# Edge phase: fetching one tile of every 27th quad row by row through the sync queue instead of the indirect gather, with the sync and vector loops unrolled to support it

A Trainium2 kernel in raw Bass, reviewed for correctness before it was run.

## The reference

~~~python
import numpy as np
import jax
import jax.numpy as jnp
def _softmax(x, axis=-1):
    return jax.nn.softmax(x, axis=axis)
def _gelu(x):
    return jax.nn.gelu(x, approximate=True)
def _silu(x):
    return jax.nn.silu(x)
def _sigmoid(x):
    return jax.nn.sigmoid(x)
def _layernorm(x, axis=-1, eps=1e-05):
    m = jnp.mean(x, axis=axis, keepdims=True)
    v = jnp.var(x, axis=axis, keepdims=True)
    return (x - m) / jnp.sqrt(v + eps)
def _scatter_add(tgt, idx, src, axis=0):
    return tgt.at[idx].add(src)
def _segment_sum(src, seg, n):
    return jax.ops.segment_sum(src, seg, n)
kernel_name = 'mk_gnn_resnorm_d1_gnn_r8_23a17b'
def setup_inputs(seed: int=0):
    np.random.seed(seed)
    _w = jnp.asarray
    def _rec_inputs():
        import jax
        import jax.numpy as jnp
        _gk = jax.random.key(seed)
        x = -0.000202 + 1 * jax.random.normal(jax.random.fold_in(_gk, 1), (12500, 160), jnp.float32)
        src = jax.random.randint(jax.random.fold_in(_gk, 2), (400000,), 0, 12500, jnp.int32)
        dst = jax.random.randint(jax.random.fold_in(_gk, 3), (400000,), 0, 12500, jnp.int32)
        _o = jnp.argsort(dst, stable=True)
        src = src[_o]
        dst = dst[_o]
        edge_attr_4 = 0.0012443 + 1.0001 * jax.random.normal(jax.random.fold_in(_gk, 12), (400000, 4), jnp.float32)
        edge_attr_64 = 0.000127647 + 1.00004 * jax.random.normal(jax.random.fold_in(_gk, 13), (400000, 64), jnp.float32)
        node_vec1 = jax.random.uniform(jax.random.fold_in(_gk, 14), (12500, 1), jnp.float32, 0.0, 1)
        return (x, src, dst, edge_attr_4, edge_attr_64, node_vec1)
    x, src, dst, edge_attr_4, edge_attr_64, node_vec1 = _rec_inputs()
    def _L0_gnn_setup():
        import jax, jax.numpy as jnp
        import numpy as np
        N, E = (5000, 80000)
        S_IN, V_IN = (64, 32)
        S_MID, V_MID = (96, 128)
        S_OUT, V_OUT = (96, 32)
        R = 64
        FC_HID = 64
        W_NUMEL = 64 + 64 + 32 + 32 + 32
        NUM_NEIGHBORS = 16.0
        def _inv(d):
            return 1.0 / jnp.sqrt(jnp.float32(d))
        def _forward(node_features, node_attr, edge_attr, edge_scalars, lin1_ws, lin1_wv, fc_w1, fc_w2, sc_ws, sc_wv, lin2_ws, lin2_wv, edge_src, edge_dst):
            n = node_features.shape[0]
            s = node_features[:, :S_IN]
            v = node_features[:, S_IN:].reshape(n, V_IN, 3)
            a = node_attr
            sc_s = s @ sc_ws * a * _inv(S_IN)
            sc_v = jnp.einsum('nci,cd->ndi', v, sc_wv) * a[:, :, None] * _inv(V_IN)
            h_s = s @ lin1_ws * a * _inv(S_IN)
            h_v = jnp.einsum('nci,cd->ndi', v, lin1_wv) * a[:, :, None] * _inv(V_IN)
            hid = jax.nn.silu(edge_scalars @ fc_w1 * _inv(R))
            w = hid @ fc_w2 * _inv(FC_HID)
            w1, w2, w3, w4, w5 = jnp.split(w, [64, 128, 160, 192], axis=-1)
            es = h_s[edge_src]
            ev = h_v[edge_src]
            e0 = edge_attr[:, :1]
            e1 = edge_attr[:, 1:4]
            m_s1 = w1 * es * e0
            m_s2 = w4 * jnp.einsum('eci,ei->ec', ev, e1) * _inv(3)
            m_v1 = (w2 * es)[:, :, None] * e1[:, None, :]
            m_v2 = w3[:, :, None] * ev * e0[:, :, None]
            m_v3 = w5[:, :, None] * jnp.cross(ev, e1[:, None, :]) * _inv(2)
            mid_s = jnp.concatenate([m_s1, m_s2], axis=-1)
            mid_v = jnp.concatenate([m_v1, m_v2, m_v3], axis=1)
            inv_nn = 1.0 / jnp.sqrt(jnp.float32(NUM_NEIGHBORS))
            agg_s = jax.ops.segment_sum(mid_s, edge_dst, num_segments=n) * inv_nn
            agg_v = jax.ops.segment_sum(mid_v, edge_dst, num_segments=n) * inv_nn
            o_s = agg_s @ lin2_ws * a * _inv(S_MID)
            o_v = jnp.einsum('nci,cd->ndi', agg_v, lin2_wv) * a[:, :, None] * _inv(V_MID)
            pre_s = sc_s + o_s
            pre_v = sc_v + o_v
            scalars = jax.nn.silu(pre_s[:, :64])
            gates = jax.nn.sigmoid(pre_s[:, 64:96])
            gated = gates[:, :, None] * pre_v
            return jnp.concatenate([scalars, gated.reshape(n, 3 * V_OUT)], axis=-1)
        key = jax.random.key(seed)
        ks = jax.random.split(key, 13)
        return {'node_features': jax.random.normal(ks[0], (N, S_IN + 3 * V_IN), jnp.float32), 'node_attr': jnp.ones((N, 1), jnp.float32), 'edge_src': jax.random.randint(ks[1], (E,), 0, N), 'edge_dst': jax.random.randint(ks[2], (E,), 0, N), 'edge_attr': jax.random.normal(ks[3], (E, 4), jnp.float32), 'edge_scalars': jax.random.normal(ks[4], (E, R), jnp.float32), 'lin1_ws': jax.random.normal(ks[5], (S_IN, S_IN), jnp.float32), 'lin1_wv': jax.random.normal(ks[6], (V_IN, V_IN), jnp.float32), 'fc_w1': jax.random.normal(ks[7], (R, FC_HID), jnp.float32), 'fc_w2': jax.random.normal(ks[8], (FC_HID, W_NUMEL), jnp.float32), 'sc_ws': jax.random.normal(ks[9], (S_IN, S_OUT), jnp.float32), 'sc_wv': jax.random.normal(ks[10], (V_IN, V_OUT), jnp.float32), 'lin2_ws': jax.random.normal(ks[11], (S_MID, S_OUT), jnp.float32), 'lin2_wv': jax.random.normal(ks[12], (V_MID, V_OUT), jnp.float32)}
    _L0_gnn_all = _L0_gnn_setup()
    _L0_gnn_in = {k: v for k, v in _L0_gnn_all.items() if k in ('lin1_ws', 'lin1_wv', 'fc_w1', 'fc_w2', 'sc_ws', 'sc_wv', 'lin2_ws', 'lin2_wv')}
    del _L0_gnn_all
    return {'x': x, 'src': src, 'dst': dst, 'edge_attr_4': edge_attr_4, 'edge_attr_64': edge_attr_64, 'node_vec1': node_vec1, 'L0_gnn_lin1_ws': _L0_gnn_in['lin1_ws'], 'L0_gnn_lin1_wv': _L0_gnn_in['lin1_wv'], 'L0_gnn_fc_w1': _L0_gnn_in['fc_w1'], 'L0_gnn_fc_w2': _L0_gnn_in['fc_w2'], 'L0_gnn_sc_ws': _L0_gnn_in['sc_ws'], 'L0_gnn_sc_wv': _L0_gnn_in['sc_wv'], 'L0_gnn_lin2_ws': _L0_gnn_in['lin2_ws'], 'L0_gnn_lin2_wv': _L0_gnn_in['lin2_wv']}
def reference(x, src, dst, edge_attr_4, edge_attr_64, node_vec1, L0_gnn_lin1_ws, L0_gnn_lin1_wv, L0_gnn_fc_w1, L0_gnn_fc_w2, L0_gnn_sc_ws, L0_gnn_sc_wv, L0_gnn_lin2_ws, L0_gnn_lin2_wv):
    import jax
    import jax.numpy as jnp
    def _L0_gnn_ref(node_features, node_attr, edge_src, edge_dst, edge_attr, edge_scalars, lin1_ws, lin1_wv, fc_w1, fc_w2, sc_ws, sc_wv, lin2_ws, lin2_wv):
        import jax, jax.numpy as jnp
        import numpy as np
        N, E = (5000, 80000)
        S_IN, V_IN = (64, 32)
        S_MID, V_MID = (96, 128)
        S_OUT, V_OUT = (96, 32)
        R = 64
        FC_HID = 64
        W_NUMEL = 64 + 64 + 32 + 32 + 32
        NUM_NEIGHBORS = 16.0
        def _inv(d):
            return 1.0 / jnp.sqrt(jnp.float32(d))
        def _forward(node_features, node_attr, edge_attr, edge_scalars, lin1_ws, lin1_wv, fc_w1, fc_w2, sc_ws, sc_wv, lin2_ws, lin2_wv, edge_src, edge_dst):
            n = node_features.shape[0]
            s = node_features[:, :S_IN]
            v = node_features[:, S_IN:].reshape(n, V_IN, 3)
            a = node_attr
            sc_s = s @ sc_ws * a * _inv(S_IN)
            sc_v = jnp.einsum('nci,cd->ndi', v, sc_wv) * a[:, :, None] * _inv(V_IN)
            h_s = s @ lin1_ws * a * _inv(S_IN)
            h_v = jnp.einsum('nci,cd->ndi', v, lin1_wv) * a[:, :, None] * _inv(V_IN)
            hid = jax.nn.silu(edge_scalars @ fc_w1 * _inv(R))
            w = hid @ fc_w2 * _inv(FC_HID)
            w1, w2, w3, w4, w5 = jnp.split(w, [64, 128, 160, 192], axis=-1)
            es = h_s[edge_src]
            ev = h_v[edge_src]
            e0 = edge_attr[:, :1]
            e1 = edge_attr[:, 1:4]
            m_s1 = w1 * es * e0
            m_s2 = w4 * jnp.einsum('eci,ei->ec', ev, e1) * _inv(3)
            m_v1 = (w2 * es)[:, :, None] * e1[:, None, :]
            m_v2 = w3[:, :, None] * ev * e0[:, :, None]
            m_v3 = w5[:, :, None] * jnp.cross(ev, e1[:, None, :]) * _inv(2)
            mid_s = jnp.concatenate([m_s1, m_s2], axis=-1)
            mid_v = jnp.concatenate([m_v1, m_v2, m_v3], axis=1)
            inv_nn = 1.0 / jnp.sqrt(jnp.float32(NUM_NEIGHBORS))
            agg_s = jax.ops.segment_sum(mid_s, edge_dst, num_segments=n) * inv_nn
            agg_v = jax.ops.segment_sum(mid_v, edge_dst, num_segments=n) * inv_nn
            o_s = agg_s @ lin2_ws * a * _inv(S_MID)
            o_v = jnp.einsum('nci,cd->ndi', agg_v, lin2_wv) * a[:, :, None] * _inv(V_MID)
            pre_s = sc_s + o_s
            pre_v = sc_v + o_v
            scalars = jax.nn.silu(pre_s[:, :64])
            gates = jax.nn.sigmoid(pre_s[:, 64:96])
            gated = gates[:, :, None] * pre_v
            return jnp.concatenate([scalars, gated.reshape(n, 3 * V_OUT)], axis=-1)
        return _forward(node_features, node_attr, edge_attr, edge_scalars, lin1_ws, lin1_wv, fc_w1, fc_w2, sc_ws, sc_wv, lin2_ws, lin2_wv, edge_src, edge_dst)
    x = _layernorm(x + _L0_gnn_ref(x, node_vec1, src, dst, edge_attr_4, edge_attr_64, L0_gnn_lin1_ws, L0_gnn_lin1_wv, L0_gnn_fc_w1, L0_gnn_fc_w2, L0_gnn_sc_ws, L0_gnn_sc_wv, L0_gnn_lin2_ws, L0_gnn_lin2_wv), axis=-1)
    return x
_drawn_inputs = setup_inputs
def setup_inputs(seed=0):
    import zlib
    import numpy as np
    out = dict(_drawn_inputs(seed))
    spreads = {}
    factors = {}
    for name, (base, spread) in spreads.items():
        noise = np.random.default_rng([zlib.crc32(name.encode()), seed]).standard_normal(out[name].shape)
        drawn = base * np.exp(spread * noise) if base else spread * noise
        out[name] = jnp.asarray(drawn.astype(out[name].dtype))
    for name, factor in factors.items():
        out[name] = (out[name] * factor).astype(out[name].dtype)
    return out
~~~

## The kernel before

This version passed the check below.

Parts that the change does not touch are left out, as marked.

~~~python
from contextlib import ExitStack
import numpy as np
import concourse.bass as bass
from concourse import mybir
F32 = mybir.dt.float32
I32 = mybir.dt.int32
ALU = mybir.AluOpType
ACT = mybir.ActivationFunctionType
AX = mybir.AxisListType
ds = bass.ds
P = 128
N, E = 12500, 400000
S, V, HID = 64, 32, 64
F = S + 3 * V
SO = S + V
WN = 2 * S + 3 * V
PW = 14 * V
K4 = 4
AW = F
TW = AW - P
EPS = 1e-5
TILES = 3128
EP = TILES * P
QT = 4
QUADS = TILES // QT
W = 32
W8 = 8
CHECKS = 9
RING = 8
ROUNDS = QUADS // RING
REST = QUADS - ROUNDS * RING
GROUP = 2
QE = QT * P
CH = QE // 2
E4_ROUNDS = 12
E4_FIRST = E4_ROUNDS * RING * QT
E4_PIECES = 8
E4_PIECE = (TILES - E4_FIRST) // E4_PIECES
assert E4_FIRST + E4_PIECES * E4_PIECE == TILES and REST % 2 == 0
NBLK = (N + P - 1) // P
LASTN = N - (NBLK - 1) * P
CB = 4
AGG_ROWS = 99 * P
SPARE = N + W
W_ORDER = [(64, 64), (192, 32), (160, 32), (128, 32), (0, 64)]
B5X, B4Z, B2A, B5Y, B2B, B4X, B5Z, B4Y, B3X, B1A = 0, 1, 2, 3, 4, 5, 6, 8, 9, 12
PICK = [(B3X, 1), (B2A, 1), (B5X, 2), (B5X, 1)]
CHUNKS = K4 * F // P
C_W = HID ** -0.5 * 16.0 ** -0.5
C_S = C_W * SO ** -0.5
C_V = C_W * P ** -0.5
def lin2_rows():
    rows = []
    for k in range(K4):
        first, step = PICK[k]
        for j in range(5):
            block, a = first + step * j, k - 1
            if block in (B1A, B1A + 1):
                rows.append((block - B1A, None, C_S))
            elif block in (B4X, B4Y, B4Z):
                assert (B4X, B4Y, B4Z)[a] == block
                rows.append((2, None, C_S * 3 ** -0.5))
            elif block in (B2A, B2B):
                rows.append((int(block == B2B), a, C_V))
            elif block in range(B3X, B3X + 3):
                rows.append((2, block - B3X, C_V))
            else:
                c = (B5X, B5Y, B5Z).index(block)
                i = 3 - a - c
                rows.append((3, i, C_V * 2 ** -0.5 * (1 if (c - i) % 3 == 1 else -1)))
    return rows
class Shared:
    pass
def picked(prod, k):
    first, step = PICK[k]
    if step == 1:
        return prod[:, V * first:V * (first + 5)]
    return prod[:, V * first:V * (first + 5 * step)].rearrange("p (b s c) -> p b s c", s=step, c=V)[:, :, 0, :]
def setup_block(nc, io, m):
    with ExitStack() as ctx:
        def sb(name, shape, dt=F32):
            return ctx.enter_context(nc.sbuf_tensor(name, shape, dt))
        def sem(name):
            return ctx.enter_context(nc.semaphore(name))
        SLOTS = 4
# ... lines 86 to 88 left out
        arow = sb("arow", [NBLK, P])
        iot = sb("iot", [P, P], I32)
        iotf = sb("iotf", [P, P])
        iotk = sb("iotk", [P, K4], I32)
        iotp = sb("iotp", [1, 2, P], I32)
        rowp = sb("rowp", [1, 2, P])
        place = sb("place", [P, 2])
        far = sb("far", [P, K4])
        dist = sb("dist", [P, W])
        iotw = sb("iotw", [P, W], I32)
        ones = sb("ones", [P, P])
        l1v = sb("l1v", [P, V])
# ... lines 101 to 115 left out
        psh = [ctx.enter_context(nc.psum_tensor(f"psh{i}", [P, 2, 512], F32)) for i in range(2)]
        psp = ctx.enter_context(nc.psum_tensor("psp", [P, 512], F32))
        psa = ctx.enter_context(nc.psum_tensor("psa", [P, 512], F32))
        psf = ctx.enter_context(nc.psum_tensor("psf", [P, 512], F32))
# ... lines 120 to 162 left out
        def _(sp):
# ... lines 164 to 169 left out
            def load_x(c, chunk, width):
                sp.dma_start(xa[:, c, 0:width], io["xT"][0:P, ds(chunk * (CB * P), width)]).then_inc(s_xin[c], 16)
                sp.dma_start(xz[:, c, :], io["xzT"][:, ds(chunk * P, P)]).then_inc(s_xin[c], 16)
            for c in range(SLOTS):
                load_x(c, c, CB * P)
            sp.dma_start(m.dst[:], io["dstT"]).then_inc(s_dst, 16)
            sp.dma_start(tbase[:], io["tile_base"].to_broadcast([P, TILES])).then_inc(s_dst, 16)
            with sp.Fori(1, rounds) as i:
                for c in range(SLOTS):
# ... lines 179 to 183 left out
            sp.dma_start(m.e4[:, 0:E4_FIRST, :], io["e4T"][:, 0:E4_FIRST, :]).then_inc(s_edge, 16)
            sp.dma_start(m.src[:], io["srcT"]).then_inc(s_edge, 16)
            for c in range(SLOTS):
                sp.wait_ge(s_hout[c], 16 * (rounds + (2 if c == 0 else 0)))
            sp.wait_ge(s_edge, 32)
        @block.gpsimd
        def _(pool):
# ... lines 191 to 194 left out
            nc.gpsimd.iota(iotw[:], pattern=[[1, W]], base=0, channel_multiplier=0).then_inc(s_iota, 1)
            nc.gpsimd.iota(iotr[:], pattern=[[P, ROUNDS - 1]], base=P, channel_multiplier=0).then_inc(s_iota, 1)
            nc.gpsimd.iota(m.spare[:], pattern=[[1, 1]], base=SPARE, channel_multiplier=1).then_inc(s_iota, 1)
        @block.vector
# ... lines 199 to 292 left out
        def _(pe):
# ... lines 294 to 314 left out
            for c in range(SLOTS):
                chunk(c, 0, [P] * CB, 32, c >= 2)
            with pe.Fori(1, rounds) as i:
                for c in range(SLOTS):
                    chunk(c, i, [P] * CB, 32 * (i + 1), True)
# ... lines 320 to 323 left out
        def _(act):
            for dst, src in loads:
                act.dma_start(dst, src).then_inc(s_w, 16)
            act.wait_ge(s_fc, 1)
            for dst, src in late:
                act.dma_start(dst, src).then_inc(s_w, 16)
            act.wait_ge(s_a, 1)
            def chunk(c, i, first):
                if not first:
                    act.wait_ge(s_hout[c], 16 * i)
                at = SLOTS * i + c
                for b in range(CB):
                    if b % 2 == 0:
                        act.wait_ge(s_hps, CB * at + b + 2)
                        act.sem_inc(s_tick, 1)
                    nc.scalar.activation(hrow[:, c, b, :], psh[c % 2][:, b // 2, F * (b % 2):F * (b % 2) + F], ACT.Copy,
                                         scale=m.a[:, ds(at * CB + b, 1)]).then_inc(s_hcp, 1)
                act.wait_ge(s_hcp, CB * (at + 1))
                act.dma_start(m.h[ds(at * (CB * P), CB * P), :].rearrange("(b p) f -> p b f", p=P),
                              hrow[:, c, :, :]).then_inc(s_hout[c], 16)
            for c in range(SLOTS):
                chunk(c, 0, True)
            with act.Fori(1, rounds) as i:
                for c in range(SLOTS):
                    chunk(c, i, False)
            act.wait_ge(s_hout[0], 16 * rounds)
            done = CB * chunks
            for b, width in enumerate([P, LASTN]):
                act.wait_ge(s_hps, done + 2)
                nc.scalar.activation(hrow[0:width, 0, b, :], psh[0][0:width, 0, F * b:F * b + F], ACT.Copy,
                                     scale=m.a[0:width, done + b:done + b + 1]).then_inc(s_hcp, 1)
            act.wait_ge(s_hcp, done + 2)
            act.dma_start(m.h[done * P:done * P + P, :], hrow[:, 0, 0, :]).then_inc(s_hout[0], 16)
            act.dma_start(m.h[done * P + P:N, :], hrow[0:LASTN, 0, 1, :]).then_inc(s_hout[0], 16)
def edge_block(nc, io, m):
    with ExitStack() as ctx:
        def sb(name, shape, dt=F32):
            return ctx.enter_context(nc.sbuf_tensor(name, shape, dt))
        def sem(name):
            return ctx.enter_context(nc.semaphore(name))
        es = sb("es", [P, 2 * CH])
        hid = sb("hid", [P, 2 * CH])
        idx = sb("idx", [P, 1], I32)
        rows = sb("rows", [P, RING * QT, F])
        prod = sb("prod", [P, 2, QT, PW])
        hot = sb("hot", [P, 2, 2 * QT, W8])
        sel = sb("sel", [P, 2, QT, K4, W8])
        tsum = sb("tsum", [P, 2, PW])
        shifts = sb("shifts", [P, 2, 2, K4, W])
        aggsb = sb("aggsb", [P, 2, AW])
        ag = sb("nag", [P, K4 * AW])
        xr = sb("nxr", [P, F])
        xs = sb("nxs", [S, P])
        xv = sb("nxv", [3 * V, P])
        turned = sb("turned", [P, CHUNKS, P])
        act_s = sb("act_s", [P, S])
        tanh_g = sb("tanh_g", [P, V])
        vec_s = sb("vec_s", [P, 3 * V])
        gate = sb("gate", [P, V])
        y = sb("y", [P, F])
        yn = sb("yn", [P, F])
        stats = sb("stats", [P, 6])
        aggr = sb("aggr", [P, 2])
        rstd = sb("rstd", [P, 1])
        dstrow = sb("dstrow", [P, P], I32)
        same = sb("same", [P, P])
        before = sb("before", [P, P])
        nbefore = sb("nbefore", [P, 2])
        rowf = sb("rowf", [P, 2])
        row = sb("row", [P, 1], I32)
        gsel = sb("gsel", [P, K4, P])
        gsum = sb("gsum", [P, K4 * AW])
        psw = [ctx.enter_context(nc.psum_tensor(f"psw{b}", [P, QT, 256], F32)) for b in range(2)]
        psx = ctx.enter_context(nc.psum_tensor("psx", [P, 2 * CH], F32))
        pst = [ctx.enter_context(nc.psum_tensor(f"pst_e{b}", [P, 512], F32)) for b in range(2)]
        psg = ctx.enter_context(nc.psum_tensor("psg", [P, 512], F32))
        e4_loaded = sem("e4_loaded")
        es_loaded = sem("es_loaded")
        hid_summed = sem("hid_summed")
        hid_ready = sem("hid_ready")
        w_ready = sem("w_ready")
        loads_seen = sem("loads_seen")
        rows_loaded = [sem(f"rows_loaded{u}") for u in range(RING)]
        hot_ready = sem("hot_ready")
        prod_ready = sem("prod_ready")
        shifts_ready = sem("shifts_ready")
        tiles_summed = sem("tiles_summed")
        tsum_copied = sem("tsum_copied")
        quad_summed = sem("quad_summed")
        agg_copied = sem("agg_copied")
        agg_stored = [sem(f"agg_stored{b}") for b in range(2)]
        n_in = [sem(f"n_in{c}") for c in range(3)]
        n_turned = sem("n_turned")
        n_freed = sem("n_freed")
        n_lin = sem("n_lin")
        n_gate = sem("n_gate")
        n_mul = sem("n_mul")
        n_res = sem("n_res")
        n_stats = sem("n_stats")
        n_aggr = sem("n_aggr")
        n_var = sem("n_var")
        n_std = sem("n_std")
# ... lines 426 to 446 left out
        def weigh(out, w, vec, blocks, frm, axes, n):
            out = out[:, :, V * blocks[0]:V * blocks[0] + 3 * V * len(blocks)] if len(blocks) > 1 and blocks[1] - blocks[0] == 3 \
                else out[:, :, V * blocks[0]:V * blocks[0] + V * len(blocks)]
            if len(blocks) > 1 and blocks[1] - blocks[0] == 3:
                out = out.rearrange("p t (i s c) -> p t i s c", s=3, c=V)[:, :, :, 0, :]
            else:
                out = out.rearrange("p t (i c) -> p t i c", c=V)
            w_part = w[:, :, frm:frm + V].unsqueeze(2).to_broadcast([P, n, len(blocks), V])
            ev = vec[:, :, S + V * axes.start:S + V * axes.stop].rearrange("p t (i c) -> p t i c", c=V)
            return nc.vector.tensor_tensor(out, w_part, ev, ALU.mult)
        def all_products(out, w, vec, n):
            weigh(out, w, vec, (B5X, B5Y, B5Z), S, range(0, 3), n)
# ... lines 459 to 463 left out
            nc.vector.tensor_tensor(w2, w[:, :, 0:S].rearrange(halves, c=V), vec[:, :, 0:S].rearrange(halves, c=V), ALU.mult)
            return nc.vector.tensor_tensor(out[:, :, V * B1A:V * B1A + S], w[:, :, S + 3 * V:WN], vec[:, :, 0:S], ALU.mult)
        main_bufs = (ag[:], xr[:], xs[:], xv[:])
        def spare_bufs(v):
            flat = rows[:, 16 * v:16 * v + K4, :].rearrange("p k f -> p (k f)")
            return flat, rows[:, 16 * v + 4, :], rows[0:S, 16 * v + 5, 0:P], rows[0:3 * V, 16 * v + 6, 0:P]
        @block.sync
        def _(sp):
            miss = sp.value_load(m.misses[0:1, 0:1], min_val=0, max_val=CHECKS * P)
            def quad(q, i, b, free):
                at = sp.value_load(m.base[0:1, ds(q, 1)], min_val=0, max_val=N - 1)
                sp.wait_ge(agg_copied, q + 1)
                sp.sem_inc(loads_seen, 1)
                if b:
                    sp.wait_ge(agg_stored[0], 16 * (i + 1))
                elif free:
                    sp.wait_ge(agg_stored[1], 16 * i)
                sp.sem_inc(loads_seen, 1)
                sp.dma_start(m.agg[ds(at, W), :].rearrange("n (k c) -> k n c", k=K4),
                             aggsb[:, b, :]).then_inc(agg_stored[b], 16)
            def node_load(k, width, bufs, c, free):
                if free:
                    sp.wait_ge(n_res, k)
                sp.sem_inc(loads_seen, 1)
                nodes, r = ds(k * P, width), slice(0, width)
                sp.dma_start(bufs[0][r, :], m.agg[nodes, :]).then_inc(n_in[c], 16)
                sp.dma_start(bufs[1][r, :], io["x"][nodes, :]).then_inc(n_in[c], 16)
                sp.dma_start(bufs[2][:, r], io["xT"][0:S, nodes]).then_inc(n_in[c], 16)
                sp.dma_start(bufs[3][:, r], io["xT"][S:F, nodes]).then_inc(n_in[c], 16)
            def node_store(k, width):
                sp.wait_ge(n_norm, k + 1)
                sp.sem_inc(loads_seen, 1)
                sp.dma_start(io["out"][ds(k * P, width), :], yn[0:width, :]).then_inc(n_out, 16)
            def round_of(R, quads, first, loading, storing):
                for u in range(quads):
                    quad(R * RING + u, R * (RING // 2) + u // 2, u % 2, not first or u >= 2)
                    if loading and u == 1:
                        node_load(R - 2, P, main_bufs, 0, storing)
                    if storing and u == RING - 1:
                        node_store(R - 3, P)
            with sp.If(miss == 0):
                round_of(0, RING, True, False, False)
                round_of(1, RING, False, False, False)
                round_of(2, RING, False, True, False)
                with sp.Fori(3, ROUNDS) as R:
                    round_of(R, RING, False, True, True)
                round_of(ROUNDS, REST, False, True, True)
                for b in range(2):
                    sp.wait_ge(agg_stored[b], 16 * (QUADS // 2))
                node_load(NBLK - 2, P, spare_bufs(0), 1, False)
                node_load(NBLK - 1, LASTN, spare_bufs(1), 2, False)
                for k in range(ROUNDS - 3, NBLK):
                    node_store(k, P if k < NBLK - 1 else LASTN)
                sp.wait_ge(n_out, 16 * NBLK)
            with sp.Else():
                sp.wait_ge(g_zero, 1)
                with sp.Fori(0, AGG_ROWS // P) as b:
                    sp.dma_start(m.agg[ds(b * P, P), :], gsum[:]).then_inc(g_cleared, 16)
                sp.wait_ge(g_cleared, 16 * (AGG_ROWS // P))
                def tile(q, u, first):
                    if not first:
                        sp.wait_ge(g_added, 16 * (QT * q + u))
                        sp.sem_inc(loads_seen, 1)
                    h = S * (u % 2)
                    sp.dma_start(es[0:S, 0:P], io["esP"][h:h + S, ds(q * CH + P * (u // 2), P)]).then_inc(g_es, 16)
                    sp.dma_start(dstrow[:], io["dst"][ds(QT * q + u, 1), :].to_broadcast([P, P])).then_inc(g_dst, 16)
                for u in range(QT):
                    tile(0, u, u == 0)
                with sp.Fori(1, QUADS) as q:
                    for u in range(QT):
                        tile(q, u, False)
                sp.wait_ge(g_added, 16 * TILES)
                node_load(0, P, main_bufs, 0, False)
                with sp.Fori(1, NBLK - 1) as k:
                    node_store(k - 1, P)
                    node_load(k, P, main_bufs, 0, True)
                node_store(NBLK - 2, P)
                node_load(NBLK - 1, LASTN, main_bufs, 0, True)
                node_store(NBLK - 1, LASTN)
                sp.wait_ge(n_out, 16 * NBLK)
        @block.gpsimd
        def _(pool):
            miss = pool.value_load(m.misses[0:1, 0:1], min_val=0, max_val=CHECKS * P)
            def gather(q, j, summed):
                u = q % RING
                if summed:
                    pool.wait_ge(tiles_summed, summed)
                t = q * QT + j
                nc.gpsimd.indirect_dma_start(
                    out=rows[:, u * QT + j, :], out_offset=None, in_=m.h,
                    in_offset=bass.IndirectOffsetOnAxis(ap=m.src[:, t:t + 1], axis=0)).then_inc(rows_loaded[u], 16)
            with pool.If(miss == 0):
                for q in range(QUADS):
                    for j in range(QT):
                        gather(q, j, max(0, q - 2) if j == 0 and q % GROUP == 0 and q >= GROUP else 0)
            with pool.Else():
                with pool.Fori(0, TILES) as t:
                    pool.wait_ge(g_idx, t + 1)
                    pool.sem_inc(g_seen, 1)
                    nc.gpsimd.indirect_dma_start(
                        out=rows[:, 0, :], out_offset=None, in_=m.h,
                        in_offset=bass.IndirectOffsetOnAxis(ap=idx[:, 0:1], axis=0)).then_inc(g_rows, 16)
                    pool.wait_ge(g_copy, t + 1)
                    pool.sem_inc(g_seen, 1)
                    nc.gpsimd.indirect_dma_start(
                        out=m.agg, out_offset=bass.IndirectOffsetOnAxis(ap=row[:, 0:1], axis=0),
                        in_=gsum[:], in_offset=None, compute_op=ALU.add).then_inc(g_added, 16)
        @block.scalar
        def _(act):
            miss = act.value_load(m.misses[0:1, 0:1], min_val=0, max_val=CHECKS * P)
            def load(r):
                act.dma_start(es[:], io["esP"][:, ds(r * (2 * CH), 2 * CH)]).then_inc(es_loaded, 16)
            def activate(r, free, following):
                act.wait_ge(hid_summed, r + 1)
# ... lines 578 to 580 left out
                if following:
                    load(r + 1)
            def copy_out(q, i, b, free):
                act.wait_ge(quad_summed, q + 1)
# ... lines 585 to 593 left out
            def node_copy(k, width):
                act.wait_ge(n_turned, 2 * k + 1)
                src = psx[:, 0:4 * P].rearrange("p (c n) -> p c n", c=4)[:, :, 0:width]
                nc.scalar.activation(turned[:, 0:4, 0:width], src, ACT.Copy).then_inc(n_freed, 1)
            def node_copy_last(k, width):
                act.wait_ge(n_turned, 2 * k + 2)
                nc.scalar.activation(turned[:, 4, 0:width], psx[:, 0:width], ACT.Copy).then_inc(n_freed, 1)
            def node_gates(k, width):
                r, col = slice(0, width), ds(k, 1)
                act.wait_ge(n_lin, k + 1)
                act.sem_inc(n_tick, 1)
# ... lines 605 to 627 left out
            with act.If(miss == 0):
# ... lines 629 to 635 left out
                round_of(2, RING, False, True, False)
                with act.Fori(3, ROUNDS) as R:
                    round_of(R, RING, False, True, True)
                round_of(ROUNDS, REST, False, True, True)
                copy_out(QUADS - 1, QUADS // 2 - 1, 1, True)
                node_copy_last(ROUNDS - 2, P)
                node_gates(ROUNDS - 2, P)
                node_std(ROUNDS - 3, P)
                node_std(ROUNDS - 2, P)
                for k in (NBLK - 2, NBLK - 1):
                    width = P if k < NBLK - 1 else LASTN
                    node_copy(k, width)
                    node_copy_last(k, width)
                    node_gates(k, width)
                    node_std(k, width)
            with act.Else():
                for q in range(E4_PIECES):
                    tiles = slice(E4_FIRST + q * E4_PIECE, E4_FIRST + (q + 1) * E4_PIECE)
                    act.dma_start(m.e4[:, tiles, :], io["e4T"][:, tiles, :]).then_inc(e4_loaded, 16)
                with act.Fori(0, TILES) as t:
                    act.wait_ge(g_hid, t + 1)
                    nc.scalar.activation(hid[0:S, 0:P], psx[0:S, 0:P], ACT.Silu,
                                         scale=HID ** -0.5).then_inc(g_act, 1)
                    act.wait_ge(g_sum, t + 1)
                    for h, bank in enumerate(pst):
                        ins = nc.scalar.activation(gsum[:, 2 * AW * h:2 * AW * h + 2 * AW], bank[:, 0:2 * AW], ACT.Copy)
                    ins.then_inc(g_copy, 1)
                def node_all(k, width):
# ... lines 664 to 666 left out
                    node_std(k, width)
                with act.Fori(0, NBLK - 1) as k:
                    node_all(k, P)
                node_all(NBLK - 1, LASTN)
        @block.vector
        def _(dve):
            miss = dve.value_load(m.misses[0:1, 0:1], min_val=0, max_val=CHECKS * P)
            def window_hits(I, u):
                tiles = ds((I * RING + u) * QT, 2 * QT)
                nc.vector.tensor_tensor(
                    hot[:, u // 2 % 2, :, :], m.win[:, 0:W8].unsqueeze(1).to_broadcast([P, 2 * QT, W8]),
                    m.local[:, tiles].unsqueeze(2).to_broadcast([P, 2 * QT, W8]), ALU.is_equal).then_inc(hot_ready, 1)
            def products(I, u, first):
                q = I * RING + u
                b = u % 2
                if not first:
                    dve.wait_ge(tiles_summed, q - 1)
                if b == 0:
                    window_hits(I, u)
                if b == 0:
                    dve.wait_ge(hot_ready, RING // 2 * I + u // 2 + 1)
                nc.vector.tensor_tensor(
                    sel[:, b, :, :, :], hot[:, u // 2 % 2, QT * b:QT * b + QT, :].unsqueeze(2).to_broadcast([P, QT, K4, W8]),
                    m.e4[:, ds(q * QT, QT), :].unsqueeze(3).to_broadcast([P, QT, K4, W8]), ALU.mult)
                dve.wait_ge(w_ready, q + 1)
                dve.wait_ge(rows_loaded[u], 16 * QT * (I + 1))
                vec = rows[:, QT * u:QT * u + QT, :]
                all_products(prod[:, b, :, :], psw[b], vec, QT).then_inc(prod_ready, 1)
                if not first:
                    dve.wait_ge(quad_summed, q - 1)
                nc.vector.tensor_tensor(
                    shifts[:, b, :, :, :].rearrange("p h k n -> p h (k n)"),
                    m.shift[:].rearrange("p k n -> p (k n)").unsqueeze(1).to_broadcast([P, 2, P]),
                    m.off[:, ds(q, 1), :].rearrange("p o h -> p (o h)").unsqueeze(2).to_broadcast([P, 2, P]),
                    ALU.is_equal).then_inc(shifts_ready, 1)
            def node_residual(k, width, x_rows, following):
                r = slice(0, width)
                vec = y[r, S:F].rearrange("p (d i) -> p d i", i=3)
                dve.wait_ge(n_freed, 3 * k + 3)
                if following:
                    dve.wait_ge(n_norm, k)
                nc.vector.tensor_scalar(gate[r, :], tanh_g[r, :], 0.5, 0.5, ALU.mult, ALU.add).then_inc(n_gate, 1)
                nc.vector.tensor_tensor(y[r, 0:S], act_s[r, :], x_rows[r, 0:S], ALU.add)
                dve.wait_ge(n_gate, k + 1)
# ... lines 711 to 738 left out
                node_variance(k, width)
                node_normalise(k, width, stored)
            def round_of(R, quads, first, finishing, stored):
                for u in range(quads):
                    products(R, u, first and u < 2)
                    if finishing and u == 2:
                        node_residual(R - 3, P, xr, stored)
                    if finishing and u == 3:
                        node_stats(R - 3, P)
                    if finishing and u == 4:
                        node_moments(R - 3, P)
                    if finishing and u == 5:
                        node_variance(R - 3, P)
                    if finishing and u == 7:
                        node_normalise(R - 3, P, stored)
            with dve.If(miss == 0):
                nc.vector.memset(prod[:, :, :, V * 7:V * 8], 0.0)
                round_of(0, RING, True, False, False)
                with dve.Fori(1, 3) as I:
                    round_of(I, RING, False, False, False)
                round_of(3, RING, False, True, False)
                with dve.Fori(4, E4_ROUNDS) as I:
                    round_of(I, RING, False, True, True)
                dve.wait_ge(e4_loaded, 16 * E4_PIECES)
                with dve.Fori(E4_ROUNDS, ROUNDS) as I:
                    round_of(I, RING, False, True, True)
                round_of(ROUNDS, REST, False, True, True)
                node_normalise(ROUNDS - 3, P, True)
                node_all(ROUNDS - 2, P, xr, True)
                node_all(NBLK - 2, P, spare_bufs(0)[1], True)
                node_all(NBLK - 1, LASTN, spare_bufs(1)[1], True)
            with dve.Else():
                nc.vector.memset(gsum[:], 0.0).then_inc(g_zero, 1)
                dve.wait_ge(e4_loaded, 16 * E4_PIECES)
                STEPS = 6
                with dve.Fori(0, TILES) as t:
                    step = [0]
                    def then(ins):
                        ins.then_inc(g_step, 1)
                        step[0] += 1
                        dve.wait_ge(g_step, t * STEPS + step[0])
                    dve.wait_ge(g_es, 16 * (t + 1))
                    dve.wait_ge(g_dst, 16 * (t + 1))
                    nc.vector.tensor_tensor(same[:], dstrow[:], m.dst[:, ds(t, 1)].to_broadcast([P, P]), ALU.is_equal).then_inc(g_step, 1)
                    step[0] += 1
                    nc.vector.tensor_copy(idx[:, 0:1], m.src[:, ds(t, 1)]).then_inc(g_idx, 1)
                    dve.wait_ge(g_step, t * STEPS + step[0])
                    then(nc.vector.tensor_tensor(before[:], same[:], m.earlier[:], ALU.mult))
                    then(nc.vector.tensor_reduce(nbefore[:, 0:1], before[:], AX.X, ALU.max))
                    then(nc.vector.tensor_tensor(rowf[:, 0:1], m.spare[:], m.dst[:, ds(t, 1)], ALU.subtract))
                    then(nc.vector.tensor_tensor(rowf[:, 1:2], rowf[:, 0:1], nbefore[:, 0:1], ALU.mult))
                    then(nc.vector.tensor_tensor(row[:], rowf[:, 1:2], m.dst[:, ds(t, 1)], ALU.add))
                    for k in range(K4):
                        nc.vector.tensor_tensor(gsel[:, k, :], same[:], m.e4[:, ds(t, 1), k].to_broadcast([P, P]), ALU.mult)
                    dve.wait_ge(g_w, t + 1)
                    dve.wait_ge(g_rows, 16 * (t + 1))
                    one, w, vec = prod[:, 0, 0:1, :], psw[0][:, 0:1, :], rows[:, 0:1, :]
                    all_products(one, w, vec, 1).then_inc(g_prod, 1)
                node_all(0, P, xr, False)
                with dve.Fori(1, NBLK - 1) as k:
                    node_all(k, P, xr, True)
                node_all(NBLK - 1, LASTN, xr, True)
        @block.tensor
        def _(pe):
            miss = pe.value_load(m.misses[0:1, 0:1], min_val=0, max_val=CHECKS * P)
            def hidden(r):
                pe.wait_ge(es_loaded, 16 * (r + 1))
                nc.tensor.matmul(psx[:], m.fc1[:], es[:], start=True, stop=True).then_inc(hid_summed, 1)
            def weights(r, b):
                if b == 0:
                    pe.wait_ge(hid_ready, r + 1)
                for c in range(2):
                    both = psw[b][:, 2 * c:2 * c + 2, :].rearrange("p t w -> p (t w)")
                    at = CH * b + P * c
                    ins = nc.tensor.matmul(both[:, 0:256 + WN], hid[:, at:at + P], m.fc2[:], start=True, stop=True)
                ins.then_inc(w_ready, 1)
            def sum_tiles(q, b):
                pe.wait_ge(prod_ready, q + 1)
                for j in range(QT):
                    ins = nc.tensor.matmul(pst[b][W * j:W * j + W, 0:PW], sel[:, b, j, :, :], prod[:, b, j, :],
# ... lines 819 to 846 left out
            def round_of(R, quads, first, turning, gating):
                rest = quads < RING
                for u in range(quads):
# ... lines 850 to 852 left out
                    if b == 0 and not (rest and u == quads - 2):
                        if gating and u in (0, 2):
                            pe.wait_ge(n_freed, 3 * R - (6 if u else 7))
                        if turning and u == 6:
                            pe.wait_ge(n_freed, 3 * R - 5)
# ... lines 858 to 885 left out
            with pe.Else():
                with pe.Fori(0, QUADS) as q:
                    for u in range(QT):
# ... lines 889 to 894 left out
                        for k in range(K4):
                            at = AW * (k % 2)
                            ins = nc.tensor.matmul(pst[k // 2][:, at:at + AW], gsel[:, k, :], picked(prod[:, 0, 0, :], k),
                                                   start=True, stop=True, skip_group_check=True)
                        ins.then_inc(g_sum, 1)
# ... lines 900 to 905 left out
                node_all(0, P, False)
                with pe.Fori(1, NBLK - 1) as k:
                    node_all(k, P, True)
                node_all(NBLK - 1, LASTN, True)
def build(nc, io):
    with ExitStack() as ctx:
        def sb(name, shape, dt=F32):
            return ctx.enter_context(nc.sbuf_tensor(name, shape, dt))
        m = Shared()
        m.h = nc.dram_tensor("h_table", (N, F), F32).ap()
        m.agg = nc.dram_tensor("agg_table", (AGG_ROWS, K4 * AW), F32).ap()
        m.src = sb("src_cols", [P, TILES], I32)
        m.dst = sb("dst_cols", [P, TILES], I32)
        m.local = sb("dst_in_window", [P, TILES])
        m.e4 = sb("e4_cols", [P, TILES, K4])
        m.base = sb("window_base", [1, QUADS], I32)
        m.off = sb("tile_offset", [P, QUADS, 2])
        m.misses = sb("misses", [1, 1], I32)
        m.a = sb("a_cols", [P, NBLK])
        m.ahalf = sb("a_half", [P, NBLK])
# ... lines 926 to 928 left out
        m.shift = sb("shift", [P, K4, W])
        m.spare = sb("spare", [P, 1], I32)
        m.fc1 = sb("fc1", [P, P])
        m.fc2 = sb("fc2", [P, 256 + WN])
        m.mscs = sb("mscs", [S, SO])
        m.mscv = sb("mscv", [3 * V, 3 * V])
        m.w5 = sb("w5", [P, CHUNKS, 2 * SO])
        setup_block(nc, io, m)
        edge_block(nc, io, m)
def kernel(x, src, dst, edge_attr_4, edge_attr_64, node_vec1, L0_gnn_lin1_ws, L0_gnn_lin1_wv, L0_gnn_fc_w1,
           L0_gnn_fc_w2, L0_gnn_sc_ws, L0_gnn_sc_wv, L0_gnn_lin2_ws, L0_gnn_lin2_wv):
    import concourse.bacc as bacc
    from concourse.bass_utils import run_bass_kernel_spmd
    x, src, dst = np.asarray(x), np.asarray(src), np.asarray(dst)
    e4, es = np.asarray(edge_attr_4), np.asarray(edge_attr_64)
    def padded(x, row):
        return np.concatenate([x, np.repeat(row, EP - E, axis=0)])
    src, dst = padded(src, src[-1:]), padded(dst, dst[-1:])
    e4, es = padded(e4, np.zeros_like(e4[:1])), padded(es, np.zeros_like(es[:1]))
    xT = np.concatenate([x[:, :S].T, x[:, S:].reshape(N, V, 3).transpose(2, 1, 0).reshape(3 * V, N)])
    chunks = -(-NBLK // CB)
    xz = np.concatenate([xT[P:F], np.zeros((V, chunks * CB * P - N), xT.dtype)], axis=1)
    arrays = {
        "x": x, "xT": xT, "xzT": xz.reshape(V, chunks, CB, P).transpose(2, 0, 1, 3).reshape(CB * V, chunks * P),
        "srcT": src.reshape(TILES, P).T, "dstT": dst.reshape(TILES, P).T, "dst": dst.reshape(TILES, P),
        "tile_base": dst.reshape(TILES, P)[:, 0:1].T,
        "e4T": e4.reshape(TILES, P, K4).transpose(1, 0, 2),
        "esP": es.reshape(QUADS, 2, 2, P, S).transpose(2, 4, 0, 1, 3).reshape(2 * S, QUADS * CH),
        "node_vec": node_vec1, "lin1_ws": L0_gnn_lin1_ws, "lin1_wv": L0_gnn_lin1_wv, "fc_w1": L0_gnn_fc_w1,
        "fc_w2": L0_gnn_fc_w2, "sc_ws": L0_gnn_sc_ws, "sc_wv": L0_gnn_sc_wv, "lin2_ws": L0_gnn_lin2_ws,
        "lin2_wv": L0_gnn_lin2_wv,
    }
    nc = bacc.Bacc("TRN2", target_bir_lowering=False, num_devices=1)
    io, launch = {}, {}
    for name, a in arrays.items():
        a = np.ascontiguousarray(a)
        launch[f"in_{name}"] = a
        io[name] = nc.dram_tensor(f"in_{name}", a.shape, mybir.dt.from_np(a.dtype), kind="ExternalInput").ap()
    io["out"] = nc.dram_tensor("out", (N, F), F32, kind="ExternalOutput").ap()
    build(nc, io)
    return run_bass_kernel_spmd(nc, [launch], core_ids=[0]).results[0]["out"]
~~~

## The change

The indirect gathers that GpSimd issues limit the edge phase, so the change moves a small share of them to the sync engine. For 27 chosen quads, the fourth tile's 128 source indices are loaded into registers and each row of `h_table` is copied by its own DMA into a staging tile, five rows a turn. The finished tile is then placed in the `rows` ring by one SBUF-to-SBUF DMA, five quads before it is needed. GpSimd skips that gather, and the vector engine waits for three gathers plus the placement, with its counts worked out in Python now that its rounds are unrolled.

~~~diff
--- before.py
+++ after.py
@@ -45,8 +45,18 @@
 W_ORDER = [(64, 64), (192, 32), (160, 32), (128, 32), (0, 64)]
 B5X, B4Z, B2A, B5Y, B2B, B4X, B5Z, B4Y, B3X, B1A = 0, 1, 2, 3, 4, 5, 6, 8, 9, 12
 PICK = [(B3X, 1), (B2A, 1), (B5X, 2), (B5X, 1)]
 CHUNKS = K4 * F // P
+ROWS_A_TURN = 5
+LOADED = 16
+FETCH_TURNS = -(-P // ROWS_A_TURN)
+FETCH_EVERY = FETCH_TURNS + 1
+FETCH_FIRST = 2 * RING
+FETCH_AHEAD = 5
+FETCHED = {q: n for n, q in enumerate(range(FETCH_FIRST + FETCH_TURNS + FETCH_AHEAD, QUADS - RING, FETCH_EVERY))}
+FETCH_TILE = QT - 1
+def gathers_before(q):
+    return sum(QT - (p in FETCHED) for p in range(q % RING, q + 1, RING))
 C_W = HID ** -0.5 * 16.0 ** -0.5
 C_S = C_W * SO ** -0.5
 C_V = C_W * P ** -0.5
 def lin2_rows():
@@ -364,8 +374,10 @@
         es = sb("es", [P, 2 * CH])
         hid = sb("hid", [P, 2 * CH])
         idx = sb("idx", [P, 1], I32)
         rows = sb("rows", [P, RING * QT, F])
+        picks = sb("picks", [1, 2, P], I32)
+        fetched = sb("fetched", [P, 2, F])
         prod = sb("prod", [P, 2, QT, PW])
         hot = sb("hot", [P, 2, 2 * QT, W8])
         sel = sb("sel", [P, 2, QT, K4, W8])
         tsum = sb("tsum", [P, 2, PW])
@@ -403,8 +415,11 @@
         hid_ready = sem("hid_ready")
         w_ready = sem("w_ready")
         loads_seen = sem("loads_seen")
         rows_loaded = [sem(f"rows_loaded{u}") for u in range(RING)]
+        picks_loaded = [sem(f"picks_loaded{b}") for b in range(2)]
+        rows_fetched = [sem(f"rows_fetched{b}") for b in range(2)]
+        fetch_placed = sem("fetch_placed")
         hot_ready = sem("hot_ready")
         prod_ready = sem("prod_ready")
         shifts_ready = sem("shifts_ready")
         tiles_summed = sem("tiles_summed")
@@ -480,8 +495,36 @@
                     sp.wait_ge(agg_stored[1], 16 * i)
                 sp.sem_inc(loads_seen, 1)
                 sp.dma_start(m.agg[ds(at, W), :].rearrange("n (k c) -> k n c", k=K4),
                              aggsb[:, b, :]).then_inc(agg_stored[b], 16)
+            pick = [sp.alloc_register(f"pick{i}") for i in range(LOADED)]
+            def fetch_turn(turn):
+                n, part = divmod(turn - FETCH_FIRST, FETCH_EVERY)
+                if turn < FETCH_FIRST or n >= len(FETCHED):
+                    return
+                b = n % 2
+                quad_of = FETCH_FIRST + FETCH_TURNS + FETCH_AHEAD + n * FETCH_EVERY
+                if part == 0:
+                    if n >= 2:
+                        sp.wait_ge(fetch_placed, 16 * (n - 1))
+                    t = quad_of * QT + FETCH_TILE
+                    if n == 0:
+                        sp.dma_start(picks[:, b, :], io["src"][t:t + 1, :]).then_inc(picks_loaded[b], 16)
+                    if n + 1 < len(FETCHED):
+                        t += FETCH_EVERY * QT
+                        sp.dma_start(picks[:, 1 - b, :], io["src"][t:t + 1, :]).then_inc(picks_loaded[1 - b], 16)
+                    sp.wait_ge(picks_loaded[b], 16 * (n // 2 + 1))
+                if part < FETCH_TURNS:
+                    for p in range(part * ROWS_A_TURN, min(P, (part + 1) * ROWS_A_TURN)):
+                        if p % LOADED == 0:
+                            sp.load(pick, picks[:, b, p:p + LOADED])
+                        at = sp.snap(pick[p % LOADED], min_val=0, max_val=N - 1)
+                        sp.dma_start(fetched[p:p + 1, b, :], m.h[ds(at, 1), :]).then_inc(rows_fetched[b], 16)
+                else:
+                    u = quad_of % RING
+                    sp.wait_ge(rows_fetched[b], 16 * P * (n // 2 + 1))
+                    sp.wait_ge(prod_ready, quad_of - RING + 1)
+                    sp.dma_start(rows[:, u * QT + FETCH_TILE, :], fetched[:, b, :]).then_inc(fetch_placed, 16)
             def node_load(k, width, bufs, c, free):
                 if free:
                     sp.wait_ge(n_res, k)
                 sp.sem_inc(loads_seen, 1)
@@ -496,17 +539,18 @@
                 sp.dma_start(io["out"][ds(k * P, width), :], yn[0:width, :]).then_inc(n_out, 16)
             def round_of(R, quads, first, loading, storing):
                 for u in range(quads):
                     quad(R * RING + u, R * (RING // 2) + u // 2, u % 2, not first or u >= 2)
+                    fetch_turn(R * RING + u)
                     if loading and u == 1:
                         node_load(R - 2, P, main_bufs, 0, storing)
                     if storing and u == RING - 1:
                         node_store(R - 3, P)
             with sp.If(miss == 0):
                 round_of(0, RING, True, False, False)
                 round_of(1, RING, False, False, False)
                 round_of(2, RING, False, True, False)
-                with sp.Fori(3, ROUNDS) as R:
+                for R in range(3, ROUNDS):
                     round_of(R, RING, False, True, True)
                 round_of(ROUNDS, REST, False, True, True)
                 for b in range(2):
                     sp.wait_ge(agg_stored[b], 16 * (QUADS // 2))
@@ -554,8 +598,10 @@
                     in_offset=bass.IndirectOffsetOnAxis(ap=m.src[:, t:t + 1], axis=0)).then_inc(rows_loaded[u], 16)
             with pool.If(miss == 0):
                 for q in range(QUADS):
                     for j in range(QT):
+                        if q in FETCHED and j == FETCH_TILE:
+                            continue
                         gather(q, j, max(0, q - 2) if j == 0 and q % GROUP == 0 and q >= GROUP else 0)
             with pool.Else():
                 with pool.Fori(0, TILES) as t:
                     pool.wait_ge(g_idx, t + 1)
@@ -688,9 +734,11 @@
                 nc.vector.tensor_tensor(
                     sel[:, b, :, :, :], hot[:, u // 2 % 2, QT * b:QT * b + QT, :].unsqueeze(2).to_broadcast([P, QT, K4, W8]),
                     m.e4[:, ds(q * QT, QT), :].unsqueeze(3).to_broadcast([P, QT, K4, W8]), ALU.mult)
                 dve.wait_ge(w_ready, q + 1)
-                dve.wait_ge(rows_loaded[u], 16 * QT * (I + 1))
+                dve.wait_ge(rows_loaded[u], 16 * gathers_before(q))
+                if q in FETCHED:
+                    dve.wait_ge(fetch_placed, 16 * (FETCHED[q] + 1))
                 vec = rows[:, QT * u:QT * u + QT, :]
                 all_products(prod[:, b, :, :], psw[b], vec, QT).then_inc(prod_ready, 1)
                 if not first:
                     dve.wait_ge(quad_summed, q - 1)
@@ -753,15 +801,15 @@
                         node_normalise(R - 3, P, stored)
             with dve.If(miss == 0):
                 nc.vector.memset(prod[:, :, :, V * 7:V * 8], 0.0)
                 round_of(0, RING, True, False, False)
-                with dve.Fori(1, 3) as I:
+                for I in range(1, 3):
                     round_of(I, RING, False, False, False)
                 round_of(3, RING, False, True, False)
-                with dve.Fori(4, E4_ROUNDS) as I:
+                for I in range(4, E4_ROUNDS):
                     round_of(I, RING, False, True, True)
                 dve.wait_ge(e4_loaded, 16 * E4_PIECES)
-                with dve.Fori(E4_ROUNDS, ROUNDS) as I:
+                for I in range(E4_ROUNDS, ROUNDS):
                     round_of(I, RING, False, True, True)
                 round_of(ROUNDS, REST, False, True, True)
                 node_normalise(ROUNDS - 3, P, True)
                 node_all(ROUNDS - 2, P, xr, True)
@@ -949,9 +997,9 @@
     chunks = -(-NBLK // CB)
     xz = np.concatenate([xT[P:F], np.zeros((V, chunks * CB * P - N), xT.dtype)], axis=1)
     arrays = {
         "x": x, "xT": xT, "xzT": xz.reshape(V, chunks, CB, P).transpose(2, 0, 1, 3).reshape(CB * V, chunks * P),
-        "srcT": src.reshape(TILES, P).T, "dstT": dst.reshape(TILES, P).T, "dst": dst.reshape(TILES, P),
+        "srcT": src.reshape(TILES, P).T, "dstT": dst.reshape(TILES, P).T, "dst": dst.reshape(TILES, P), "src": src.reshape(TILES, P),
         "tile_base": dst.reshape(TILES, P)[:, 0:1].T,
         "e4T": e4.reshape(TILES, P, K4).transpose(1, 0, 2),
         "esP": es.reshape(QUADS, 2, 2, P, S).transpose(2, 4, 0, 1, 3).reshape(2 * S, QUADS * CH),
         "node_vec": node_vec1, "lin1_ws": L0_gnn_lin1_ws, "lin1_wv": L0_gnn_lin1_wv, "fc_w1": L0_gnn_fc_w1,
~~~

## The check

The check is the build for the chip, then a run in the instruction-level simulator with its race detector on. The run must end, and the outputs must be finite and agree with the reference within bounds. The ways it can end:

A. it passes
B. a data race: two accesses to the same memory (SBUF, PSUM or DRAM) that nothing orders, a PSUM bank conflict among them
C. a semaphore race: a wait that different increments can meet, or an increment or clear that is not ordered with a wait and can change what the wait sees
D. deadlock or hang: instructions wait on each other for ever, whether the build finds the cycle, the simulator stops, or the run times out
E. NaN or inf turns up in an output or on the way
F. wrong values: finite, but they differ from the reference by more than the check allows
G. a read of memory that was never written or still holds another tile's data, or an access out of bounds
H. the build refuses the kernel: no space, an operand or instruction that the hardware rules do not allow, or a check of the builder such as low-precision accumulation
I. the chip stops the program with an error

## The review, before the run

**Schedule.** `FETCH_TURNS` is 26 and `FETCH_EVERY` is 27. `FETCHED` is `range(47, 774, 27)`: 27 quads, from 47 to 749. Fetch n starts at sync turn 16+27n and places at turn 42+27n, which is `quad_of - 5`. The last placement is at turn 744. Later turns give n ≥ 27 and return. Every quad that GpSimd skips is therefore placed.

**`rows` slot.** Placement writes `rows[:, u * QT + FETCH_TILE, :]` after `sp.wait_ge(prod_ready, quad_of - RING + 1)`. That covers the slot's last reader, products of quad_of−8, and through it the older gather. The reader waits `fetch_placed >= 16 * (FETCHED[q] + 1)`. The next writer, the gather for quad_of+8, waits for `tiles_summed` of at least quad_of+5, long after that reader. The three remaining gathers write other tiles of the slot. The pool's own wait sits on `j == 0`, which is never skipped.

**`rows_loaded` counts.** `gathers_before(q)` sums 4, or 3 for a fetched quad, over q, q−8 and so on. That is exactly what the pool issues on that semaphore. It needs a Python integer q, and every vector round is now unrolled.

**`fetched`.** Two halves. Fetch n first waits `fetch_placed >= 16 * (n - 1)`, so placement n−2 has finished reading that half. `rows_fetched[b]` rises by 16·128 = 2048 per use and is waited for in full. Its largest value is 14·2048 = 28672, below the 50048 already used for `g_added`.

**`fetch_placed` mixing.** Placement n+1 is issued at turn 69+27n, after `agg_copied` reached 70+27n. That implies products of quad 47+27n, which already passed their wait for placement n. Increments from two placements are therefore never open against one wait. The sync wait for n−1 placements is likewise already met when placement n−1 is issued.

**`picks`.** Fetch n loads the indices of n+1 into the other half. The counts `16 * (n // 2 + 1)` match: half 0 serves n = 0, 2, 4 and half 1 serves 1, 3, 5. The overwritten half was last read by `sp.load` for fetch n−1. Row DMAs followed that load on the same queue, and the sync engine waited for them before placing. The order closes even if program order alone is not trusted.

**Registers.** `sp.load` runs at p = 0, 16, …, 112 and p = 112 ends at 128, so it stays in bounds. Turns of five rows straddle loads, but each `pick[p % LOADED]` is read before its reload. `sp.snap` gives each row its own value, so no cached address goes stale.

**Deadlock.** The new edge is vector quad q waiting on sync turn q−5. Sync turn t needs `agg_copied >= t+1`. The vector engine already requires `quad_summed >= q-1` at quad q, and the scalar copy-out appears to run one quad behind, so this needs products up to about t+2. `node_load` at u = 1 needs the residual after u = 2, and `node_store` at u = 7 needs normalise after u = 7. All of these lag at most about two or three quads, inside the five allowed. The sync engine's new `prod_ready` wait asks only for products of quad_of−8, and its other new waits are on its own DMAs.

**Data and space.** `io["src"][t, p]` is the same element as `m.src[p, t]`, and stepping t by `FETCH_EVERY * QT` reaches the next quad. `m.h` is complete: the setup sync code waits for every `s_hout`. The new tensors cost 1024 + 1280 bytes per partition on a visible total near 170 KiB, against about 208 KiB usable by the Trainium skill's SBUF page. PSUM is untouched. The change takes five more semaphores.

**Unrolling.** The bodies and wait values equal the former loop trips. `spare_bufs` still overwrites `rows` only after all stores. The arithmetic is unchanged.

**Least trusted.** The register path: a 16-register `sp.load`, 3456 snaps in one branch, and register allocation over that unrolled block. Next is the five-quad lead, because part of the tensor and scalar order is not shown.

A 0.81, B 0.04, C 0.02, D 0.04, E 0.005, F 0.02, G 0.015, H 0.045, I 0.005

Forecast: A

## The result

The version passed the check.

## An earlier try

An earlier version of this change failed with a semaphore race:

~~~text
SemaphoreRace: SP (I-3866) waits for semaphore $142 picks_loaded >= 48, which can be met by SP (I-2441) (incremented it to 48) and also by SP (I-3864) (incremented it to 64): on hardware the wait may pass after either.
~~~

From that version to this one:

~~~diff
--- before.py
+++ after.py
@@ -410,19 +410,19 @@
         pst = [ctx.enter_context(nc.psum_tensor(f"pst_e{b}", [P, 512], F32)) for b in range(2)]
         psg = ctx.enter_context(nc.psum_tensor("psg", [P, 512], F32))
         e4_loaded = sem("e4_loaded")
         es_loaded = sem("es_loaded")
         hid_summed = sem("hid_summed")
         hid_ready = sem("hid_ready")
         w_ready = sem("w_ready")
         loads_seen = sem("loads_seen")
         rows_loaded = [sem(f"rows_loaded{u}") for u in range(RING)]
-        picks_loaded = sem("picks_loaded")
+        picks_loaded = [sem(f"picks_loaded{b}") for b in range(2)]
         rows_fetched = [sem(f"rows_fetched{b}") for b in range(2)]
         fetch_placed = sem("fetch_placed")
         hot_ready = sem("hot_ready")
         prod_ready = sem("prod_ready")
         shifts_ready = sem("shifts_ready")
         tiles_summed = sem("tiles_summed")
         tsum_copied = sem("tsum_copied")
         quad_summed = sem("quad_summed")
         agg_copied = sem("agg_copied")
@@ -502,26 +502,23 @@
                 if turn < FETCH_FIRST or n >= len(FETCHED):
                     return
                 b = n % 2
                 quad_of = FETCH_FIRST + FETCH_TURNS + FETCH_AHEAD + n * FETCH_EVERY
                 if part == 0:
                     if n >= 2:
                         sp.wait_ge(fetch_placed, 16 * (n - 1))
                     t = quad_of * QT + FETCH_TILE
                     if n == 0:
-                        sp.dma_start(picks[:, b, :], io["src"][t:t + 1, :]).then_inc(picks_loaded, 16)
+                        sp.dma_start(picks[:, b, :], io["src"][t:t + 1, :]).then_inc(picks_loaded[b], 16)
                     if n + 1 < len(FETCHED):
                         t += FETCH_EVERY * QT
-                        sp.dma_start(picks[:, 1 - b, :], io["src"][t:t + 1, :]).then_inc(picks_loaded, 16)
-                    if n == 0:
-                        sp.wait_ge(picks_loaded, 32)
-                    else:
-                        sp.wait_ge(picks_loaded, 16 * (n + 1))
+                        sp.dma_start(picks[:, 1 - b, :], io["src"][t:t + 1, :]).then_inc(picks_loaded[1 - b], 16)
+                    sp.wait_ge(picks_loaded[b], 16 * (n // 2 + 1))
                 if part < FETCH_TURNS:
                     for p in range(part * ROWS_A_TURN, min(P, (part + 1) * ROWS_A_TURN)):
                         if p % LOADED == 0:
                             sp.load(pick, picks[:, b, p:p + LOADED])
                         at = sp.snap(pick[p % LOADED], min_val=0, max_val=N - 1)
                         sp.dma_start(fetched[p:p + 1, b, :], m.h[ds(at, 1), :]).then_inc(rows_fetched[b], 16)
                 else:
                     u = quad_of % RING
                     sp.wait_ge(rows_fetched[b], 16 * P * (n // 2 + 1))
~~~

## Which parts matter

Each of these was run through the same check:

- the change without its part at lines 484 to 500 (from `def node_load(k, width, bufs, c, free):`) of the kernel before: deadlocked ("DeadlockException: Deadlock detected! / simulate(): machine quiescent with 29 timeline(s) still parked — deadlock: /   core 0 I-1595: parked on SemWait { wait: SyncWait { sync_type: semaphore, id: 153, ant_name: Some("agg_copied"), wait_mode: sem_ge_imm, wait_value: Some(48), wait_reg: None }, receive_overhead_ns: 0 }")
- the change without its part at lines 558 to 692 (from `gather(q, j, max(0, q - 2) if j == 0 and q % GROUP == 0 and q >= GROUP`) of the kernel before: failed with a data race ("RaceCondition: Single-core race (core 0) / WRITE(rows) without proper synchronization with prior op WRITE(rows) that updates rows_loaded7 to 384, but this WRITE only waited on rows_loaded7 >= 320. Both are SDMA packets (numbered per (queue, engine) ring, over the whole run, in the order their producers registered them): prior is packets on SWDGE queue 0 (qPoolDynamic) engines 0,1,2,3,4,5,6,7,8,9,10,11,12,13,14,15 (#191 on engine 0); current is packets on HWDGE queue of SP (qSPDynamicHW) engines 0,1,2,3,4,5,6,7,8,9,10,11,12,13,14,15 (#252 on engine 0): di")

## Why

The change adds a second producer for one tile of `rows` and several DMA chains on the sync engine. Each rests on counts that can be met in one way alone.

**`picks_loaded`.** The earlier try decides this. With one semaphore, fetch 0 loads twice (16, 32) and waits for 32. Fetch 1 loads for fetch 2 (48) and waits for 32, which is already met. Fetch 2 loads for fetch 3 (64) and waits for 48.

The load that raises to 48 had never been waited for, so, as far as any wait shows, the two loads could be open together. The report names this pair: `picks_loaded >= 48` met by the increment to 48 or to 64. The Trainium skill's page on DMA says increments of two in-flight DMAs can mix in this way.

Now `sp.wait_ge(picks_loaded[b], 16 * (n // 2 + 1))` counts one half only. The next load into half b is issued in fetch n+1, after this wait.

**`fetch_placed`.** This semaphore is shared by all placements and has a similar shape. Placement n−1 is issued at turn 15+27n. One turn later fetch n waits `sp.wait_ge(fetch_placed, 16 * (n - 1))`, which asks for placement n−2.

It is safe because placement n−2 feeds quad 27n−7. Turn 15+27n has already waited for `agg_copied` of 16+27n, and the vector engine passed its own wait for that placement before then. A lead above 27 quads would remove this argument (not run).

**The `rows` slot.** `sp.wait_ge(prod_ready, quad_of - RING + 1)` orders the placement after the products of quad_of−8. For quad 47 (slot 7) that is quad 39, whose wait is `rows_loaded7` of 16·4·5 = 320.

Leaving out the part with the pool's skip and the vector's counts raced with exactly these numbers: the gather that raises `rows_loaded7` to 384, against a placement that "only waited on rows_loaded7 >= 320". The `continue` in the pool loop removes that second writer.

The next gather into the slot, for quad 55, follows the gate at quad 54. That gate wants `tiles_summed` of 52, which covers quad 47.

**`rows_loaded` counts.** For quad 47 `gathers_before` gives 5·4+3 = 23, so the wait is 368. Keeping the old 384 would need a gather of quad 55, which stands behind that same gate. The two would stop each other (not run).

The skip is also safe because `FETCH_TILE` is 3 and the pool's wait hangs on `j == 0`. Skipping tile 0 would drop the gate at even fetched quads such as 74 (not run).

**Progress.** The placement for quad q comes at sync turn q−5, after `quad(...)` of that turn. Without the sync fetch part the run deadlocked, and the message shows a wait parked at `agg_copied` 48. That is `quad` for q = 47, the first fetched quad, whose products wait for a placement that is never issued.

**`fetched`.** All 128 row DMAs of a fetch are awaited at the full 2048 per use, so no wait counts a subset. The half is rewritten only after placement n−2.

**Not settled.** Each left-out part removes several lines together, so neither run tests the `prod_ready` wait or the `fetched` wait alone. How small the lead of five may become was not run. The tensor and scalar order is partly left out of the listing, so the progress argument rests there on the passing run.

## On a chip

The pass covers the values and the ordering in the simulator; whether the change makes the edge phase faster on a chip is not shown. The Trainium skill's page on DMA gives each transfer a roughly fixed cost of about 2 µs and advises coalescing small ones, and the code issues 3456 single-row DMAs of 640 bytes on one queue.

## The review in hindsight

The forecast was right. The step that decided it was following each count to a single event: `gathers_before` against the gathers really issued, the slot's old gather through `prod_ready`, and the question whether two placements are ever open against one wait. The 320 and 384 of the second left-out run agree with its slot argument.

One point stays implicit under `picks`. The review checked that "The counts `16 * (n // 2 + 1)` match" and that the overwritten half had been read. It noted that the halves serve alternate fetches, but did not say outright whether the load for n+1, issued just before the wait for n, could satisfy that wait. Here it cannot, since it raises the other half's semaphore, but that is where the earlier try failed. The mixing question was put by name to `fetch_placed` and not to this semaphore.

The deadlock paragraph estimated the lag with "appears to run one quad behind" from partly unseen code and marked that lead as less trusted, which was fair. The place it trusted least, the register path, gave no trouble.

## What to carry to other kernels

When a prefetch issues the next load before it waits for the current one, give each buffer half its own semaphore; with one shared count the wait can be met by either load. Where several DMAs do share a semaphore, show by counting either that the wait asks for the total of every DMA that can be issued before it passes, or that the earlier one was already observed before the later one is issued. When one write of a ring slot moves to another engine, the old writer must be skipped, the new write ordered after the slot's last reader, every wait total on that slot recounted from there on, and any gate attached to the skipped instruction kept.
